# Edge-record scatter in the prepare stage: staging buffers and their copy loop replaced by unrolled indirect DMAs straight from the record tile

A Trainium2 kernel in raw Bass, reviewed for correctness before it was run.

## The reference

~~~python
import numpy as np
import jax
import jax.numpy as jnp
def _softmax(x, axis=-1):
    return jax.nn.softmax(x, axis=axis)
def _gelu(x):
    return jax.nn.gelu(x, approximate=True)
def _silu(x):
    return jax.nn.silu(x)
def _sigmoid(x):
    return jax.nn.sigmoid(x)
def _layernorm(x, axis=-1, eps=1e-05):
    m = jnp.mean(x, axis=axis, keepdims=True)
    v = jnp.var(x, axis=axis, keepdims=True)
    return (x - m) / jnp.sqrt(v + eps)
def _scatter_add(tgt, idx, src, axis=0):
    return tgt.at[idx].add(src)
def _segment_sum(src, seg, n):
    return jax.ops.segment_sum(src, seg, n)
kernel_name = 'mk_gnn_ffn_d2_gnn_r32_13c8d6'
def setup_inputs(seed: int=0):
    np.random.seed(seed)
    _w = jnp.asarray
    def _rec_inputs():
        import jax
        import jax.numpy as jnp
        _gk = jax.random.key(seed)
        x = -0.0006008 + 1.001 * jax.random.normal(jax.random.fold_in(_gk, 1), (3125, 256), jnp.float32)
        _s = jax.random.randint(jax.random.fold_in(_gk, 2), (25000,), 0, 3125, jnp.int32)
        _d = jax.random.randint(jax.random.fold_in(_gk, 3), (25000,), 0, 3125, jnp.int32)
        _loop = jnp.arange(3125, dtype=jnp.int32)
        src = jnp.concatenate([_s, _d, _loop])
        dst = jnp.concatenate([_d, _s, _loop])
        _o = jnp.argsort(dst, stable=True)
        src = src[_o]
        dst = dst[_o]
        edge_attr_16 = 0.000130101 + 1.00012 * jax.random.normal(jax.random.fold_in(_gk, 11), (53125, 16), jnp.float32)
        return (x, src, dst, edge_attr_16)
    x, src, dst, edge_attr_16 = _rec_inputs()
    def _L0_gnn_setup():
        import jax, jax.numpy as jnp
        import numpy as np
        N, NODE_DIM, EDGE_DIM, HIDDEN, E = (10000, 256, 16, 512, 10000)
        key = jax.random.key(seed)
        ks = jax.random.split(key, 12)
        def lin(kw, kb, fan_in, fan_out):
            bound = 1.0 / np.sqrt(fan_in)
            W = jax.random.uniform(kw, (fan_in, fan_out), jnp.float32, -bound, bound)
            b = jax.random.uniform(kb, (fan_out,), jnp.float32, -bound, bound)
            return (W, b)
        node_features = jax.random.normal(ks[0], (N, NODE_DIM), jnp.float32)
        edge_index = jax.random.randint(ks[1], (2, E), 0, N, jnp.int32)
        edge_features = jax.random.normal(ks[2], (E, EDGE_DIM), jnp.float32)
        mW1, mb1 = lin(ks[3], ks[4], 2 * NODE_DIM + EDGE_DIM, HIDDEN)
        mW2, mb2 = lin(ks[5], ks[6], HIDDEN, NODE_DIM)
        uW1, ub1 = lin(ks[7], ks[8], 2 * NODE_DIM, HIDDEN)
        uW2, ub2 = lin(ks[9], ks[10], HIDDEN, NODE_DIM)
        return {'node_features': node_features, 'edge_index': edge_index, 'edge_features': edge_features, 'mW1': mW1, 'mb1': mb1, 'mW2': mW2, 'mb2': mb2, 'uW1': uW1, 'ub1': ub1, 'uW2': uW2, 'ub2': ub2}
    _L0_gnn_all = _L0_gnn_setup()
    _L0_gnn_in = {k: v for k, v in _L0_gnn_all.items() if k in ('mW1', 'mb1', 'mW2', 'mb2', 'uW1', 'ub1', 'uW2', 'ub2')}
    del _L0_gnn_all
    def _L0_ffn_setup():
        import jax, jax.numpy as jnp
        import numpy as np
        B, A = (128, 8)
        IN, OUT = (256, 256)
        SH1, SH2 = (256, 128)
        EH1, EH2 = (128, 64)
        E, TOPK = (4, 2)
        def _shared_mlp(x, W1, b1, W2, b2, W3, b3):
            h = jax.nn.relu(x @ W1 + b1)
            h = jax.nn.relu(h @ W2 + b2)
            return h @ W3 + b3
        def _experts_mlp(x, eW1, eb1, eW2, eb2, eW3, eb3):
            h = jax.nn.relu(jnp.einsum('baf,efh->ebah', x, eW1) + eb1[:, None, None, :])
            h = jax.nn.relu(jnp.einsum('ebah,ehg->ebag', h, eW2) + eb2[:, None, None, :])
            o = jnp.einsum('ebag,ego->ebao', h, eW3) + eb3[:, None, None, :]
            return jnp.moveaxis(o, 0, -1)
        key = jax.random.key(seed)
        ks = jax.random.split(key, 16)
        s = 0.05
        return {'x': jax.random.normal(ks[0], (B, A, IN), jnp.float32), 'sW1': jax.random.normal(ks[1], (IN, SH1), jnp.float32) * s, 'sb1': jnp.zeros((SH1,), jnp.float32), 'sW2': jax.random.normal(ks[2], (SH1, SH2), jnp.float32) * s, 'sb2': jnp.zeros((SH2,), jnp.float32), 'sW3': jax.random.normal(ks[3], (SH2, OUT), jnp.float32) * s, 'sb3': jnp.zeros((OUT,), jnp.float32), 'eW1': jax.random.normal(ks[4], (E, IN, EH1), jnp.float32) * s, 'eb1': jnp.zeros((E, EH1), jnp.float32), 'eW2': jax.random.normal(ks[5], (E, EH1, EH2), jnp.float32) * s, 'eb2': jnp.zeros((E, EH2), jnp.float32), 'eW3': jax.random.normal(ks[6], (E, EH2, OUT), jnp.float32) * s, 'eb3': jnp.zeros((E, OUT), jnp.float32), 'gW': jax.random.normal(ks[7], (IN, E), jnp.float32) * s, 'gb': jnp.zeros((E,), jnp.float32)}
    _L0_ffn_all = _L0_ffn_setup()
    _L0_ffn_in = {k: v for k, v in _L0_ffn_all.items() if k in ('sW1', 'sb1', 'sW2', 'sb2', 'sW3', 'sb3', 'eW1', 'eb1', 'eW2', 'eb2', 'eW3', 'eb3', 'gW', 'gb')}
    del _L0_ffn_all
    def _L1_gnn_setup():
        import jax, jax.numpy as jnp
        import numpy as np
        N_NODES = 3125
        N_EDGES = 100000
        D_IN = 256
        D_HID = 256
        D_OUT = 256
        def _sage_conv(x, src, tgt, W_l, b_l, W_r):
            n = x.shape[0]
            msgs = x[src]
            agg = jax.ops.segment_sum(msgs, tgt, num_segments=n)
            deg = jax.ops.segment_sum(jnp.ones((src.shape[0],), x.dtype), tgt, num_segments=n)
            agg = agg / jnp.maximum(deg, 1.0)[:, None]
            return agg @ W_l + b_l + x @ W_r
        key = jax.random.key(seed)
        ks = jax.random.split(key, 8)
        x = jax.random.normal(ks[0], (N_NODES, D_IN), dtype=jnp.float32)
        edge_index = jax.random.randint(ks[1], (2, N_EDGES), 0, N_NODES, dtype=jnp.int64)
        s1 = 1.0 / np.sqrt(D_IN)
        s2 = 1.0 / np.sqrt(D_HID)
        return {'x': x, 'edge_index': edge_index, 'W_l1': jax.random.uniform(ks[2], (D_IN, D_HID), jnp.float32, -s1, s1), 'b1': jnp.zeros((D_HID,), jnp.float32), 'W_r1': jax.random.uniform(ks[3], (D_IN, D_HID), jnp.float32, -s1, s1), 'W_l2': jax.random.uniform(ks[4], (D_HID, D_OUT), jnp.float32, -s2, s2), 'b2': jnp.zeros((D_OUT,), jnp.float32), 'W_r2': jax.random.uniform(ks[5], (D_HID, D_OUT), jnp.float32, -s2, s2)}
    _L1_gnn_all = _L1_gnn_setup()
    _L1_gnn_in = {k: v for k, v in _L1_gnn_all.items() if k in ('W_l1', 'b1', 'W_r1', 'W_l2', 'b2', 'W_r2')}
    del _L1_gnn_all
    def _L1_ffn_setup():
        import jax, jax.numpy as jnp
        import numpy as np
        B, S, D = (8, 128, 256)
        H = 4 * D
        CAPACITY = 0.5
        key = jax.random.key(seed)
        ks = jax.random.split(key, 6)
        x = jax.random.normal(ks[0], (B, S, D), dtype=jnp.float32)
        attention_mask = jnp.zeros((B, 1, 1, S), dtype=jnp.float32)
        wr = jax.random.normal(ks[1], (D, 1), dtype=jnp.float32) * 0.02
        br = jnp.zeros((1,), dtype=jnp.float32)
        w1 = jax.random.normal(ks[2], (D, H), dtype=jnp.float32) * 0.02
        b1 = jnp.zeros((H,), dtype=jnp.float32)
        w2 = jax.random.normal(ks[3], (H, D), dtype=jnp.float32) * 0.02
        b2 = jnp.zeros((D,), dtype=jnp.float32)
        return {'x': x, 'attention_mask': attention_mask, 'wr': wr, 'br': br, 'w1': w1, 'b1': b1, 'w2': w2, 'b2': b2}
    _L1_ffn_all = _L1_ffn_setup()
    _L1_ffn_in = {k: v for k, v in _L1_ffn_all.items() if k in ('attention_mask', 'wr', 'br', 'w1', 'b1', 'w2', 'b2')}
    del _L1_ffn_all
    return {'x': x, 'src': src, 'dst': dst, 'edge_attr_16': edge_attr_16, 'L0_gnn_mW1': _L0_gnn_in['mW1'], 'L0_gnn_mb1': _L0_gnn_in['mb1'], 'L0_gnn_mW2': _L0_gnn_in['mW2'], 'L0_gnn_mb2': _L0_gnn_in['mb2'], 'L0_gnn_uW1': _L0_gnn_in['uW1'], 'L0_gnn_ub1': _L0_gnn_in['ub1'], 'L0_gnn_uW2': _L0_gnn_in['uW2'], 'L0_gnn_ub2': _L0_gnn_in['ub2'], 'L0_ffn_sW1': _L0_ffn_in['sW1'], 'L0_ffn_sb1': _L0_ffn_in['sb1'], 'L0_ffn_sW2': _L0_ffn_in['sW2'], 'L0_ffn_sb2': _L0_ffn_in['sb2'], 'L0_ffn_sW3': _L0_ffn_in['sW3'], 'L0_ffn_sb3': _L0_ffn_in['sb3'], 'L0_ffn_eW1': _L0_ffn_in['eW1'], 'L0_ffn_eb1': _L0_ffn_in['eb1'], 'L0_ffn_eW2': _L0_ffn_in['eW2'], 'L0_ffn_eb2': _L0_ffn_in['eb2'], 'L0_ffn_eW3': _L0_ffn_in['eW3'], 'L0_ffn_eb3': _L0_ffn_in['eb3'], 'L0_ffn_gW': _L0_ffn_in['gW'], 'L0_ffn_gb': _L0_ffn_in['gb'], 'L1_gnn_W_l1': _L1_gnn_in['W_l1'], 'L1_gnn_b1': _L1_gnn_in['b1'], 'L1_gnn_W_r1': _L1_gnn_in['W_r1'], 'L1_gnn_W_l2': _L1_gnn_in['W_l2'], 'L1_gnn_b2': _L1_gnn_in['b2'], 'L1_gnn_W_r2': _L1_gnn_in['W_r2'], 'L1_ffn_attention_mask': _L1_ffn_in['attention_mask'], 'L1_ffn_wr': _L1_ffn_in['wr'], 'L1_ffn_br': _L1_ffn_in['br'], 'L1_ffn_w1': _L1_ffn_in['w1'], 'L1_ffn_b1': _L1_ffn_in['b1'], 'L1_ffn_w2': _L1_ffn_in['w2'], 'L1_ffn_b2': _L1_ffn_in['b2']}
def reference(x, src, dst, edge_attr_16, L0_gnn_mW1, L0_gnn_mb1, L0_gnn_mW2, L0_gnn_mb2, L0_gnn_uW1, L0_gnn_ub1, L0_gnn_uW2, L0_gnn_ub2, L0_ffn_sW1, L0_ffn_sb1, L0_ffn_sW2, L0_ffn_sb2, L0_ffn_sW3, L0_ffn_sb3, L0_ffn_eW1, L0_ffn_eb1, L0_ffn_eW2, L0_ffn_eb2, L0_ffn_eW3, L0_ffn_eb3, L0_ffn_gW, L0_ffn_gb, L1_gnn_W_l1, L1_gnn_b1, L1_gnn_W_r1, L1_gnn_W_l2, L1_gnn_b2, L1_gnn_W_r2, L1_ffn_attention_mask, L1_ffn_wr, L1_ffn_br, L1_ffn_w1, L1_ffn_b1, L1_ffn_w2, L1_ffn_b2):
    import jax
    import jax.numpy as jnp
    def _L0_gnn_ref(node_features, edge_index, edge_features, mW1, mb1, mW2, mb2, uW1, ub1, uW2, ub2):
        import jax, jax.numpy as jnp
        import numpy as np
        N, NODE_DIM, EDGE_DIM, HIDDEN, E = (10000, 256, 16, 512, 10000)
        i_idx = edge_index[0]
        j_idx = edge_index[1]
        node_i = node_features[i_idx]
        node_j = node_features[j_idx]
        msg_input = jnp.concatenate([node_i, node_j, edge_features], axis=-1)
        h = jax.nn.relu(msg_input @ mW1 + mb1)
        messages = h @ mW2 + mb2
        aggregated = jax.ops.segment_sum(messages, i_idx, num_segments=node_features.shape[0])
        update_input = jnp.concatenate([node_features, aggregated], axis=-1)
        u = jax.nn.relu(update_input @ uW1 + ub1)
        updated = u @ uW2 + ub2
        return node_features + updated
    def _L0_ffn_ref(x, sW1, sb1, sW2, sb2, sW3, sb3, eW1, eb1, eW2, eb2, eW3, eb3, gW, gb):
        import jax, jax.numpy as jnp
        import numpy as np
        B, A = (128, 8)
        IN, OUT = (256, 256)
        SH1, SH2 = (256, 128)
        EH1, EH2 = (128, 64)
        E, TOPK = (4, 2)
        def _shared_mlp(x, W1, b1, W2, b2, W3, b3):
            h = jax.nn.relu(x @ W1 + b1)
            h = jax.nn.relu(h @ W2 + b2)
            return h @ W3 + b3
        def _experts_mlp(x, eW1, eb1, eW2, eb2, eW3, eb3):
            h = jax.nn.relu(jnp.einsum('baf,efh->ebah', x, eW1) + eb1[:, None, None, :])
            h = jax.nn.relu(jnp.einsum('ebah,ehg->ebag', h, eW2) + eb2[:, None, None, :])
            o = jnp.einsum('ebag,ego->ebao', h, eW3) + eb3[:, None, None, :]
            return jnp.moveaxis(o, 0, -1)
        all_out = _experts_mlp(x, eW1, eb1, eW2, eb2, eW3, eb3)
        shared = _shared_mlp(x, sW1, sb1, sW2, sb2, sW3, sb3)
        gates = jax.nn.softmax(x @ gW + gb, axis=-1)
        topv, topi = jax.lax.top_k(gates, TOPK)
        topw = jax.nn.softmax(topv, axis=-1)
        sel = jnp.take_along_axis(all_out, topi[:, :, None, :], axis=-1)
        gated = jnp.sum(sel * topw[:, :, None, :], axis=-1)
        return shared + gated
    def _L1_gnn_ref(x, edge_index, W_l1, b1, W_r1, W_l2, b2, W_r2):
        import jax, jax.numpy as jnp
        import numpy as np
        N_NODES = 3125
        N_EDGES = 100000
        D_IN = 256
        D_HID = 256
        D_OUT = 256
        def _sage_conv(x, src, tgt, W_l, b_l, W_r):
            n = x.shape[0]
            msgs = x[src]
            agg = jax.ops.segment_sum(msgs, tgt, num_segments=n)
            deg = jax.ops.segment_sum(jnp.ones((src.shape[0],), x.dtype), tgt, num_segments=n)
            agg = agg / jnp.maximum(deg, 1.0)[:, None]
            return agg @ W_l + b_l + x @ W_r
        src, tgt = (edge_index[0], edge_index[1])
        h = jax.nn.relu(_sage_conv(x, src, tgt, W_l1, b1, W_r1))
        logits = _sage_conv(h, src, tgt, W_l2, b2, W_r2)
        return logits
    def _L1_ffn_ref(x, attention_mask, wr, br, w1, b1, w2, b2):
        import jax, jax.numpy as jnp
        import numpy as np
        B, S, D = (8, 128, 256)
        H = 4 * D
        CAPACITY = 0.5
        b, s, d = x.shape
        weights = (jnp.einsum('bsd,do->bso', x, wr) + br)[..., 0]
        k = max(1, int(CAPACITY * s))
        kk = k - 1 if k > 1 else 1
        _, idx = jax.lax.top_k(weights, k)
        sel_idx = idx[:, :kk]
        sel = jnp.take_along_axis(x, sel_idx[:, :, None], axis=1)
        h = jax.nn.gelu(jnp.einsum('bkd,dh->bkh', sel, w1) + b1)
        y = jnp.einsum('bkh,hd->bkd', h, w2) + b2
        w_sel = jnp.take_along_axis(weights, sel_idx, axis=1)
        y = y * w_sel[..., None]
        batch_idx = jnp.arange(b)[:, None]
        processed = jnp.zeros_like(x).at[batch_idx, sel_idx].set(y)
        return processed + x
    edge_index = jnp.stack([src, dst])
    x = x + _L0_gnn_ref(_layernorm(x, axis=-1), edge_index, edge_attr_16, L0_gnn_mW1, L0_gnn_mb1, L0_gnn_mW2, L0_gnn_mb2, L0_gnn_uW1, L0_gnn_ub1, L0_gnn_uW2, L0_gnn_ub2)
    x = x + _L0_ffn_ref(_layernorm(x, axis=-1)[None], L0_ffn_sW1, L0_ffn_sb1, L0_ffn_sW2, L0_ffn_sb2, L0_ffn_sW3, L0_ffn_sb3, L0_ffn_eW1, L0_ffn_eb1, L0_ffn_eW2, L0_ffn_eb2, L0_ffn_eW3, L0_ffn_eb3, L0_ffn_gW, L0_ffn_gb)[0]
    x = x + _L1_gnn_ref(_layernorm(x, axis=-1), edge_index, L1_gnn_W_l1, L1_gnn_b1, L1_gnn_W_r1, L1_gnn_W_l2, L1_gnn_b2, L1_gnn_W_r2)
    x = x + _L1_ffn_ref(_layernorm(x, axis=-1)[None], L1_ffn_attention_mask, L1_ffn_wr, L1_ffn_br, L1_ffn_w1, L1_ffn_b1, L1_ffn_w2, L1_ffn_b2)[0]
    return x
_drawn_inputs = setup_inputs
def setup_inputs(seed=0):
    import zlib
    import numpy as np
    out = dict(_drawn_inputs(seed))
    spreads = {'L0_ffn_sb1': (0.0, 0.8),
     'L0_ffn_sb2': (0.0, 0.394),
     'L0_ffn_sb3': (0.0, 0.1),
     'L0_ffn_eb1': (0.0, 0.8),
     'L0_ffn_eb2': (0.0, 0.8),
     'L0_ffn_eb3': (0.0, 0.1),
     'L0_ffn_gb': (0.0, 0.701),
     'L1_gnn_b1': (0.0, 0.339),
     'L1_gnn_b2': (0.0, 0.1),
     'L1_ffn_b1': (0.0, 0.8),
     'L1_ffn_b2': (0.0, 0.8)}
    factors = {'edge_attr_16': 4.216,
     'L0_gnn_mb1': 5.108,
     'L0_gnn_ub1': 8.0,
     'L0_gnn_ub2': 4.384,
     'L0_ffn_eW1': 2.753,
     'L1_ffn_wr': 5.375,
     'L1_ffn_w1': 8.0,
     'L1_ffn_w2': 8.0}
    for name, (base, spread) in spreads.items():
        noise = np.random.default_rng([zlib.crc32(name.encode()), seed]).standard_normal(out[name].shape)
        drawn = base * np.exp(spread * noise) if base else spread * noise
        out[name] = jnp.asarray(drawn.astype(out[name].dtype))
    for name, factor in factors.items():
        out[name] = (out[name] * factor).astype(out[name].dtype)
    return out
~~~

## The kernel before

This version passed the check below.

Parts that the change does not touch are left out, as marked.

~~~python
from contextlib import ExitStack
import concourse.bass as bass
from concourse import mybir
ALU = mybir.AluOpType
ACT = mybir.ActivationFunctionType
AX = mybir.AxisListType
F32 = mybir.dt.float32
F32R = mybir.dt.float32r
F16 = mybir.dt.float16
BF16 = mybir.dt.bfloat16
I32 = mybir.dt.int32
U32 = mybir.dt.uint32
I16 = mybir.dt.int16
P = 128
N_NODES = 3125
D = 256
KD = D // P
HID = 512
KH = HID // P
N_EDGES = 53125
EDGE_DIM = 16
NT = -(-N_NODES // P)
NPAD = NT * P
EC = -(-N_EDGES // P)
EPAD = EC * P
GROUP = 2 * P
NG = (N_EDGES + NT * (GROUP - 1)) // GROUP
NSLOT = NG * GROUP
NCOL = 2 * NG
REC = 2 + 2 * EDGE_DIM
CH = 5
NCH = NT // CH
EPS = 1e-5
HB = 8
UNROLL = HB
TAB = EC // NT // UNROLL * UNROLL
BATCH = 8
class Names:
    pass
class Mem:
    def __init__(self, nc, ctx, prefix=""):
        self.nc, self.ctx, self.prefix, self.sems = nc, ctx, prefix, []
    def sb(self, name, shape, dt=F32):
        return self.ctx.enter_context(self.nc.sbuf_tensor(self.prefix + name, shape, dt))
    def ps(self, name, shape, dt=F32):
        return self.ctx.enter_context(self.nc.psum_tensor(self.prefix + name, shape, dt))
    def sem(self, name):
        self.sems.append(self.nc.alloc_semaphore(self.prefix + name))
        return self.sems[-1]
    def clear_sems(self):
        for sem in self.sems:
            self.nc.sync.sem_clear(sem)
            self.nc.release_semaphore(sem)
class Chain:
    def __init__(self, eng, sem):
        self.eng, self.sem, self.n = eng, sem, 0
    def link(self, ins):
        ins.then_inc(self.sem, 1)
        self.n += 1
        self.eng.wait_ge(self.sem, self.n)
def chunks(eng):
    yield 0
    with eng.Fori(1, NCH) as c:
        yield c
def load_ahead(eng, load, store, after_first=None):
    load(0)
    if after_first:
        after_first()
    load(1)
    store(0)
    with eng.Fori(1, NCH - 1) as c:
        load(c + 1)
        store(c)
    store(NCH - 1)
def wait_past(eng, sem, count):
    if not (isinstance(count, int) and count == 0):
        eng.wait_ge(sem, count)
def layer_norm_chunk(dve, done, at, x, xn, stats, small):
    for t in range(CH):
        dve.bn_stats(stats[:, t, :], x[:, t, :]).then_inc(done, 1)
    dve.wait_ge(done, at + CH)
    mean, var, rstd, diff, diff2 = (small[:, n, :] for n in range(5))
    dve.tensor_tensor(mean, stats[:, :, 1], stats[:, :, 4], ALU.add).then_inc(done, 1)
    dve.tensor_tensor(diff, stats[:, :, 1], stats[:, :, 4], ALU.subtract).then_inc(done, 1)
    dve.tensor_tensor(var, stats[:, :, 2], stats[:, :, 5], ALU.add).then_inc(done, 1)
    dve.wait_ge(done, at + CH + 3)
    dve.tensor_scalar(mean, mean, 0.5, None, ALU.mult).then_inc(done, 1)
    dve.tensor_tensor(diff2, diff, diff, ALU.mult).then_inc(done, 1)
    dve.tensor_scalar(var, var, 1.0 / D, EPS, ALU.mult, ALU.add).then_inc(done, 1)
    dve.wait_ge(done, at + CH + 6)
    dve.scalar_tensor_tensor(out=var, in0=diff2, scalar=0.25, in1=var, op0=ALU.mult, op1=ALU.add).then_inc(done, 1)
    dve.wait_ge(done, at + CH + 7)
    bits = rstd.bitcast(I32)
    dve.tensor_scalar(bits, var.bitcast(I32), 1, None, ALU.logical_shift_right).then_inc(done, 1)
    dve.wait_ge(done, at + CH + 8)
    dve.tensor_scalar(bits, bits, -1.0, float(0x5F3759DF), ALU.mult, ALU.add).then_inc(done, 1)
    for n in range(NEWTON):
        first = at + CH + 9 + 4 * n
        dve.wait_ge(done, first)
        dve.tensor_tensor(diff, rstd, rstd, ALU.mult).then_inc(done, 1)
# ... lines 101 to 105 left out
        dve.tensor_tensor(rstd, rstd, diff, ALU.mult).then_inc(done, 1)
    dve.wait_ge(done, at + CH + 9 + 4 * NEWTON)
    for t in range(CH):
        dve.tensor_scalar(xn[:, t, :], x[:, t, :], mean[:, t:t + 1], rstd[:, t:t + 1], ALU.subtract,
                          ALU.mult).then_inc(done, 1)
NEWTON = 4
LN_STEPS = 2 * CH + 9 + 4 * NEWTON
def stage_constants(nc, C):
    with ExitStack() as ctx:
        m = Mem(nc, ctx)
        s_iota, s_done = m.sem("s_iota"), m.sem("s_const")
        with nc.Block() as block:
            @block.gpsimd
            def _(pool):
                pool.iota(C.iota_i[:, :], [[1, P]], base=0, channel_multiplier=0).then_inc(s_iota, 1)
                pool.iota(C.iota_h[:, :], [[1, NCOL]], base=0, channel_multiplier=0,
                          allow_small_or_imprecise_dtypes=True).then_inc(s_iota, 1)
                pool.iota(C.part_i[:, :], [[0, 1]], base=0, channel_multiplier=1).then_inc(s_iota, 1)
            @block.vector
            def _(dve):
                step = Chain(dve, s_done)
                dve.wait_ge(s_iota, 3)
                step.link(dve.tensor_copy(C.iota_f[:, :], C.iota_i[:, :]))
                step.link(dve.tensor_copy(C.iota_b[:, :], C.iota_i[:, :]))
                step.link(dve.tensor_copy(C.part_f[:, :], C.part_i[:, :]))
                step.link(dve.tensor_scalar(C.ident[:, :], C.iota_f[:, :], C.part_f[:, 0:1], None, ALU.is_equal))
                step.link(dve.tensor_scalar(C.before[:, :], C.iota_f[:, :], C.part_f[:, 0:1], None, ALU.is_gt))
                step.link(dve.memset(C.ones[:, :], 1.0))
                step.link(dve.memset(C.zeros[:, :], 0.0))
                step.link(dve.memset(C.zeros_w[:, :], 0.0))
def stage_prepare(nc, C, A, S):
    with ExitStack() as ctx:
        m = Mem(nc, ctx)
        key = [m.sb(f"key{k}", [P, EC], I32) for k in range(2)]
        hi_i = m.sb("hi_i", [P, EC], I32)
        hi16 = [m.sb(f"hi16_{k}", [P, EC], I16) for k in range(2)]
        lo_i = m.sb("lo_i", [P, EC], I32)
        pos = m.sb("pos", [P, EC])
        pad_pos = m.sb("pad_pos", [P, EC])
        iota_c = m.sb("iota_c", [P, EC])
        slot_src = m.sb("slot_src", [P, EC], U32)
        slot_dst = m.sb("slot_dst", [P, EC], I32)
        lane, col = m.sb("lane", [P, EC]), m.sb("col", [P, EC])
        val = m.sb("val", [P, 2, EC])
        ends = m.sb("ends", [P, NT + 1])
        cnt = m.sb("cnt", [P, NT])
        grp_i = m.sb("grp_i", [P, NT], I32)
        grp = m.sb("grp", [P, NT])
        start = m.sb("start", [P, NT])
        off = m.sb("off", [P, NT])
        hit = m.sb("hit", [P, NT])
        gk_i = m.sb("gk_i", [P, 2], I32)
        gk = m.sb("gk", [P, 2])
        bkt_f = m.sb("bkt_f", [P, 2])
        bkt_i = m.sb("bkt_i", [P, 2], I32)
        recs = m.sb("recs", [P, EC, REC])
        fill = m.sb("fill", [P, 29, REC])
        stage = [m.sb(f"stage{b}", [P, BATCH, REC]) for b in range(2)]
        stage_pos = [m.sb(f"stage_pos{b}", [P, BATCH], U32) for b in range(2)]
        lane_one = [m.sb(f"lane_one{b}", [P, P], F16) for b in range(HB)]
        lane_hot = [m.sb(f"lane_hot{b}", [P, 2, P], F16) for b in range(HB)]
        col_hot = [m.sb(f"col_hot{b}", [P, NCOL], F16) for b in range(HB)]
        member = m.sb("member", [P, NT, EC], BF16)
        rank = m.sb("rank", [P, NT, EC])
        with ExitStack() as early:
            attr = Mem(nc, early).sb("attr", [P, EC * EDGE_DIM])
        xc = m.sb("xc", [P, CH, D])
        xnc = m.sb("xnc", [P, CH, D])
        xtc = m.sb("xtc", [P, KD, CH * P])
        w_pq = m.sb("w_pq", [P, 2, KD, HID])
        p_out = [m.sb(f"p_out{b}", [P, HID]) for b in range(2)]
        q_out = [m.sb(f"q_out{b}", [P, HID]) for b in range(2)]
        stats = m.sb("stats", [P, CH, 6])
        small = m.sb("small", [P, 5, CH])
        acc = [m.ps(f"acc{k}", [P, HID]) for k in range(2)]
        tr = [m.ps(f"tr{k}", [P, HID]) for k in range(2)]
        pq = [[m.ps(f"pq{h}{b}", [P, HID]) for b in range(2)] for h in range(2)]
        s_key, s_attr, s_fill, s_filled = m.sem("s_key"), m.sem("s_attr"), m.sem("s_fill"), m.sem("s_filled")
        s_padkey = m.sem("s_padkey")
        s_iota = m.sem("s_iota_c")
        s_dve = m.sem("s_dve")
        s_cnt, s_sum = m.sem("s_cnt"), m.sem("s_sum")
        s_high, s_low = m.sem("s_high"), m.sem("s_low")
        s_order = m.sem("s_order")
        s_staged = m.sem("s_staged")
        s_scat = [m.sem(f"s_scat{b}") for b in range(2)]
        s_lane, s_col, s_scaled = m.sem("s_lane"), m.sem("s_col"), m.sem("s_scaled")
        s_hot_used, s_table = m.sem("s_hot_used"), m.sem("s_table")
        s_bkt, s_bkt_out, s_bkt_in = m.sem("s_bkt"), m.sem("s_bkt_out"), m.sem("s_bkt_in")
        s_w, s_x = m.sem("s_w"), m.sem("s_x")
        s_ln = m.sem("s_ln")
        s_tr, s_xt = m.sem("s_tr"), m.sem("s_xt")
        s_pq, s_p, s_q = m.sem("s_pq"), m.sem("s_p"), m.sem("s_q")
        s_pst, s_qst = [m.sem(f"s_pst{b}") for b in range(2)], [m.sem(f"s_qst{b}") for b in range(2)]
        s_xnst, s_xtst = m.sem("s_xnst"), m.sem("s_xtst")
        s_stage = [m.sem(f"s_stage{b}") for b in range(2)]
        with nc.Block() as block:
            @block.sync
            def _(sp):
                for k, src in enumerate((A.src, A.dst)):
                    sp.dma_start(key[k][:, :], src.rearrange("(p c) -> p c", c=EC)).then_inc(s_key, 16)
                sp.dma_start(attr[:, :], A.edge_attr.rearrange("(p c) w -> p (c w)", c=EC)).then_inc(s_attr, 16)
                sp.wait_ge(s_fill, 3)
                recs_v = S.recs[0:NSLOT, :].rearrange("(n p r) w -> n p (r w)", p=P, r=29)
                for n in range(NSLOT // (29 * P)):
                    sp.dma_start(recs_v[n], fill[:, :, :].rearrange("p r w -> p (r w)")).then_inc(s_filled, 16)
                sp.wait_ge(s_low, 1)
                sp.wait_ge(s_order, 1)
                for h in range(2):
                    sp.dma_start(w_pq[:, h, :, :],
                                 A.mW1[h * D:(h + 1) * D, :].rearrange("(k p) n -> p k n", p=P)).then_inc(s_w, 16)
                sp.wait_ge(s_order, 2)
                def fill_stages(i):
                    for b in range(2):
                        at = (2 * i + b) * BATCH
                        wait_past(sp, s_scat[b], 16 * BATCH * i)
                        sp.dma_start(stage[b][:, :, :].rearrange("p c w -> p (c w)"),
                                     recs[:, bass.ds(at, BATCH), :].rearrange("p c w -> p (c w)")).then_inc(s_stage[b], 16)
                        sp.dma_start(stage_pos[b][:, :], slot_src[:, bass.ds(at, BATCH)]).then_inc(s_stage[b], 16)
                fill_stages(0)
                with sp.Fori(1, EC // (2 * BATCH)) as i:
                    fill_stages(i)
            @block.gpsimd
            def _(pool):
                pool.memset(fill[:, :, 0:1], -1.0).then_inc(s_fill, 1)
                pool.memset(fill[:, :, 1:2].bitcast(U32), 0).then_inc(s_fill, 1)
                pool.memset(fill[:, :, 2:REC], 0.0).then_inc(s_fill, 1)
                pool.iota(lo_i[:, :], [[1, EC]], base=NSLOT, channel_multiplier=0).then_inc(s_iota, 1)
                pool.iota(gk_i[:, :], [[1, 2]], base=0, channel_multiplier=2).then_inc(s_iota, 1)
                pool.wait_ge(s_attr, 16)
                pool.wait_ge(s_high, 1)
                pool.tensor_tensor(recs[:, :, 2 + EDGE_DIM:REC], attr[:, :].rearrange("p (c w) -> p c w", w=EDGE_DIM),
                                   recs[:, :, 2:2 + EDGE_DIM], ALU.subtract).then_inc(s_low, 1)
                pool.wait_ge(s_filled, 16 * (NSLOT // (29 * P)))
                with pool.Fori(0, EC // (2 * BATCH)) as i:
                    for b in range(2):
                        pool.wait_ge(s_stage[b], 32 * i + 32)
                        pool.nop(nofuse=True)
                        for j in range(BATCH):
                            pool.indirect_dma_start(
                                S.recs[:, :], bass.IndirectOffsetOnAxis(ap=stage_pos[b][:, j:j + 1], axis=0),
                                stage[b][:, j, :], None).then_inc(s_scat[b], 16)
                for b in range(2):
                    pool.wait_ge(s_scat[b], 16 * BATCH * (EC // (2 * BATCH)))
            @block.scalar
            def _(act):
                act.wait_ge(s_attr, 16)
                act.activation(recs[:, :, 2:2 + EDGE_DIM].bitcast(F32R),
                               attr[:, :].rearrange("p (c w) -> p c w", w=EDGE_DIM), ACT.Copy).then_inc(s_high, 1)
                act.wait_ge(s_bkt, 1)
                act.dma_start(S.bucket.rearrange("(p j) -> p j", j=2), bkt_i[0:NG // 2, :]).then_inc(s_bkt_out, 16)
                act.wait_ge(s_bkt_out, 16)
                act.dma_start(C.bucket[0:1, 0, :], S.bucket.rearrange("(a k) -> a k", a=1)).then_inc(s_bkt_in, 16)
                act.wait_ge(s_bkt, 2)
                act.dma_start(S.bucket2.rearrange("(p j) -> p j", j=2), bkt_i[0:NG // 2, :]).then_inc(s_bkt_out, 16)
                act.wait_ge(s_bkt_out, 32)
                act.dma_start(C.bucket[0:1, 1, :], S.bucket2.rearrange("(a k) -> a k", a=1)).then_inc(s_bkt_in, 16)
                def scaled(c, b):
                    act.wait_ge(s_lane, c + 1)
                    for k in range(2):
                        act.activation(lane_hot[b][:, k, :], lane_one[b][:, :], ACT.Copy,
                                       scale=val[:, k, bass.ds(c, 1)]).then_inc(s_scaled, 1)
                x_v = A.x.rearrange("(t p) d -> p t d", p=P)
                act.wait_ge(s_low, 1)
                for c in chunks(act):
                    wait_past(act, s_ln, LN_STEPS * c)
                    act.dma_start(xc[:, :, :], x_v[:, bass.ds(c * CH, CH), :]).then_inc(s_x, 16)
                    act.wait_ge(s_ln, LN_STEPS * c + LN_STEPS)
                    act.dma_start(S.xn.rearrange("(t p) d -> p t d", p=P)[:, bass.ds(c * CH, CH), :],
                                  xnc[:, :, :]).then_inc(s_xnst, 16)
                    wait_past(act, s_xtst, 16 * c)
                    for k in range(KD):
                        for h in range(2):
                            w = 4 * P if h == 0 else P
                            act.wait_ge(s_tr, 4 * c + 2 * k + h + 1)
                            act.activation(xtc[:, k, 4 * P * h:4 * P * h + w], tr[h][:, 0:w],
                                           ACT.Copy).then_inc(s_xt, 1)
                    act.wait_ge(s_xt, 4 * c + 4)
                    act.dma_start(S.xnT.rearrange("(k p) n -> p k n", p=P)[:, :, bass.ds(c * CH * P, CH * P)],
                                  xtc[:, :, :]).then_inc(s_xtst, 16)
                    def take_projections(t):
                        b, uses = t % 2, (CH + 1 - t % 2) // 2
                        act.wait_ge(s_pq, 2 * CH * c + 2 * t + 1)
                        wait_past(act, s_pst[b], 16 * (uses * c + t // 2))
                        act.activation(p_out[b][:, :], pq[0][b][:, :], ACT.Copy).then_inc(s_p, 1)
                        act.wait_ge(s_pq, 2 * CH * c + 2 * t + 2)
                        wait_past(act, s_qst[b], 16 * (uses * c + t // 2))
                        act.activation(q_out[b][:, :], pq[1][b][:, :], ACT.Copy).then_inc(s_q, 1)
                        act.wait_ge(s_q, CH * c + t + 1)
# ... lines 295 to 297 left out
                    for t in range(CH):
                        with act.Fori(0, TAB // UNROLL) as g:
                            for h in range(UNROLL):
                                scaled((CH * c + t) * TAB + UNROLL * g + h, h % HB)
                        if t > 0:
                            take_projections(t - 1)
                    take_projections(CH - 1)
                with act.Fori(NT * TAB // UNROLL, EC // UNROLL) as g:
                    for h in range(UNROLL):
                        scaled(UNROLL * g + h, h % HB)
# ... lines 308 to 314 left out
            def _(dve):
# ... lines 316 to 319 left out
                for k in range(2):
# ... lines 321 to 326 left out
                    if k == 0:
                        dve.tensor_copy(recs[:, :, 0], lo_i[:, :]).then_inc(s_dve, 1)
                        dve.tensor_scalar(val[:, 0, :], key[0][:, :], float(-NPAD // 2), None, ALU.add).then_inc(s_dve, 1)
                        dve.tensor_copy(recs[:, :, 1].bitcast(I32), key[1][:, :]).then_inc(s_dve, 1)
                        step.n += 4
                    else:
# ... lines 333 to 342 left out
                    step.link(dve.memset(ends[:, 0:1], 0.0))
                    step.link(dve.tensor_copy(ends[:, 1:NT + 1], rank[:, :, EC - 1]))
                    step.link(dve.tensor_tensor(cnt[:, :], ends[:, 1:NT + 1], ends[:, 0:NT], ALU.subtract))
                    dve.sem_inc(s_cnt, 1)
# ... lines 347 to 362 left out
                    step.link(dve.scalar_tensor_tensor(out=pad_pos[:, :], in0=hi16[k][:, :], scalar=float(NT),
                                                       in1=iota_c[:, :], op0=ALU.is_equal, op1=ALU.mult))
                    slot = slot_src if k == 0 else slot_dst
                    step.link(dve.tensor_tensor(slot[:, :], pos[:, :], pad_pos[:, :], ALU.add))
                    if k == 0:
                        dve.sem_inc(s_order, 2)
                    if k == 1:
                        dve.wait_ge(s_bkt_in, 16)
# ... lines 371 to 389 left out
                for c in chunks(dve):
# ... lines 391 to 394 left out
                    for t in range(CH):
                        with dve.Fori(0, TAB // UNROLL) as g:
                            for b in range(UNROLL):
                                hot((CH * c + t) * TAB + UNROLL * g + b, b % HB)
                with dve.Fori(NT * TAB // UNROLL, EC // UNROLL) as g:
                    for b in range(UNROLL):
                        hot(UNROLL * g + b, b % HB)
# ... lines 402 to 406 left out
            def _(pe):
                for k in range(2):
                    pe.wait_ge(s_cnt, k + 1)
                    pe.matmul(acc[0][:, 0:NT], C.before[:, :], cnt[:, :], start=True, stop=True)
                    pe.matmul(acc[1][:, 0:NT], C.ones[:, :], cnt[:, :], start=True, stop=True).then_inc(s_sum, 1)
                def place(c, b):
                    pe.wait_ge(s_col, c + 1)
# ... lines 414 to 422 left out
                pe.wait_ge(s_bkt, 2)
                edge_of_table(True)
                pe.sem_inc(s_hot_used, HB)
                pe.wait_ge(s_w, 32)
                for c in chunks(pe):
# ... lines 428 to 437 left out
                    for t in range(CH):
                        with pe.Fori(0, TAB // UNROLL) as g:
                            for b in range(UNROLL):
                                place((CH * c + t) * TAB + UNROLL * g + b, b % HB)
                        if t == 0:
                            pe.wait_ge(s_xt, 4 * c + 4)
                        for h, freed in enumerate((s_p, s_q)):
# ... lines 445 to 448 left out
                            last.then_inc(s_pq, 1)
                with pe.Fori(NT * TAB // UNROLL, EC // UNROLL) as g:
                    for b in range(UNROLL):
                        place(UNROLL * g + b, b % HB)
                edge_of_table(False)
def stage_edge_network(nc, C, A, S):
    with ExitStack() as ctx:
        m = Mem(nc, ctx)
        GB, TB = 4, 8
        G, T = 2 * GB, 2 * TB
        NI = NG // G
# ... lines 460 to 465 left out
        w_cat = m.sb("w_cat", [P, HID], F32R)
        rb = [m.sb(f"rb{b}", [P, GB, 2 * REC]) for b in range(2)]
        wide = [m.sb(f"wide{b}", [P, 2, P]) for b in range(2)]
        hot = [m.sb(f"hot{b}", [P, 2, P], F32R) for b in range(4)]
# ... lines 470 to 481 left out
        s_h, s_add, s_relu, s_low, s_sum, s_acc = (
            m.sem(n) for n in ("e_h", "e_add", "e_relu", "e_low", "e_sum", "e_acc"))
        recs_v = S.recs[0:NSLOT, :].rearrange("(g p j) w -> p g (j w)", p=P, j=2)
        def ahead(i, q, n):
            return (i, q + n) if q + n < G else (i + 1, q + n - G)
        def behind(i, q, n):
            return (i, q - n) if q >= n else (i - 1, q - n + G)
        def edges(i, step):
            step(0, True, False)
            with i.Fori(1, NI - 1) as it:
                step(it, False, False)
            step(NI - 1, False, True)
        with nc.Block() as block:
            @block.sync
            def _(sp):
# ... lines 497 to 504 left out
                for c in range(NCH):
                    sp.dma_start(p_hl[:, c * CH:(c + 1) * CH, 1, :].bitcast(F32), chunk(S.p, c)).then_inc(s_p[c], 16)
                with sp.Fori(1, NI) as i:
                    for b in range(2):
                        sp.wait_ge(s_add, T * i + TB * b - TB)
                        sp.dma_start(rb[b][:, :, :], recs_v[:, bass.ds(G * i + GB * b, GB), :]).then_inc(s_rec[b], 16)
            @block.gpsimd
            def _(pool):
# ... lines 513 to 517 left out
                def gathers(i, first, last):
                    for b in range(2):
                        pool.wait_ge(s_rec[b], 16 * i + 16)
                        pool.nop(nofuse=True)
                        for r in range(TB):
                            if not (first and b == 0):
                                pool.wait_ge(s_add, T * i + TB * b - TB + r + 1)
                                pool.nop(nofuse=True)
                            at = (r % 2) * REC + 1
                            pool.indirect_dma_start(
                                qg[r][:, :], None, S.q[:, :],
                                bass.IndirectOffsetOnAxis(ap=rb[b][:, r // 2, at:at + 1].bitcast(U32), axis=0)
                            ).then_inc(s_gath[r], 16)
                edges(pool, gathers)
            @block.scalar
            def _(act):
# ... lines 534 to 542 left out
                def widen(i, q):
                    b = q // GB
                    act.wait_ge(s_rec[b], 16 * i + 16)
                    src = rb[b][:, q % GB, :].rearrange("p (j w) -> p j w", w=REC)[:, :, 2:REC]
                    for h in range(2):
                        act.activation(wide[q % 2][:, :, 32 * h:32 * h + 32], src, ACT.Copy).then_inc(s_wide, 1)
# ... lines 549 to 570 left out
            def _(dve):
# ... lines 572 to 581 left out
                def one_hot(i, q):
                    b = q // GB
                    dve.wait_ge(s_rec[b], 16 * i + 16)
                    for j in range(2):
                        dve.tensor_scalar(hot[q % 4][:, j, :], C.iota_f[:, :], rb[b][:, q % GB, j * REC:j * REC + 1],
                                          None, ALU.is_equal).then_inc(s_hot, 1)
                def accumulate(i, q, bucket):
# ... lines 589 to 632 left out
            def _(pe):
# ... lines 634 to 641 left out
                def hidden(i, q, bucket, first):
                    pe.wait_ge(s_trs, 2 * (G * i + q) + 2)
                    for j in range(2):
# ... lines 645 to 651 left out
                        pe.matmul(p_h[t % 4][:, :], trs[q % 2][:, j, :], w_cat[:, :], start=False,
                                  stop=True).then_inc(s_h, 1)
                def sums(i, q, first):
                    if not (first and q < 2):
                        pe.wait_ge(s_acc, 2 * (G * i + q) - 2)
                    for j in range(2):
                        t = 2 * q + j
                        pe.wait_ge(s_relu, T * i + t + 1)
                        if j == 0:
                            pe.matmul(p_sum[q % 2][:, :], hot[q % 4][:, j, :].bitcast(F32), hb[t % 4][:, :],
                                      start=True, stop=False)
                        else:
                            pe.matmul(p_sum[q % 2][:, :], hot[q % 4][:, j, :], h_hi[q % 2][:, :],
                                      start=False, stop=False)
                            pe.wait_ge(s_low, G * i + q + 1)
                            pe.matmul(p_sum[q % 2][:, :], hot[q % 4][:, j, :], h_lo[q % 2][:, :],
                                      start=False, stop=True).then_inc(s_sum, 1)
                def body(i, first, last):
                    if first:
# ... lines 671 to 685 left out
                edges(pe, body)
def load_buckets(nc, eng, ap):
    return nc.values_load_multi_w_load_instructions(ap, engines=[eng.engine], min_val=0, max_val=NT - 1)[1]
class Banks:
    def __init__(self, m, name, n, per):
# ... lines 691 to 699 left out
HALVES = ((0, 3), (3, CH))
# ... lines 701 to 707 left out
def take_transposed(act, c, dst, tr, full, empty, blocks=KD):
    for k in range(blocks):
        for h, (a, b) in enumerate(HALVES):
            act.wait_ge(full, 2 * blocks * c + 2 * k + h + 1)
            act.activation(dst[:, k, a * P:b * P], tr[h][:, 0:(b - a) * P], ACT.Copy).then_inc(empty, 1)
def chunk(ap, c):
    return ap.rearrange("(t p) d -> p t d", p=P)[:, bass.ds(c * CH, CH), :]
def rows_on_partitions(w, p=P):
    return w.rearrange("(k p) n -> p k n", p=p)
# ... lines 717 to 720 left out
def stage_update(nc, C, A, S):
    with ExitStack() as ctx:
# ... lines 723 to 736 left out
        NA, NV = 2 * KD + 2 * KH, CH
# ... lines 738 to 746 left out
        with nc.Block() as block:
            @block.sync
            def _(sp):
                sp.dma_start(S.deg.rearrange("(t p) -> p t", p=P), C.deg_src[:, :],
                             allow_slow_non_contiguous=True).then_inc(s_deg, 16)
                def biases():
                    sp.wait_ge(s_zero, 2)
# ... lines 754 to 784 left out
            def _(act):
                act.dma_start(w2[:, :, :], rows_on_partitions(A.mW2)).then_inc(s_w, 16)
                act.dma_start(u1[:, :, :], rows_on_partitions(A.uW1)).then_inc(s_w, 16)
                act.dma_start(u2[:, :, :], rows_on_partitions(A.uW2)).then_inc(s_w, 16)
                act.dma_start(u1b[:, :], by_feature(A.ub1), allow_slow_non_contiguous=True).then_inc(s_w, 16)
                act.dma_start(u2b[:, 0, :], on_all(A.ub2)).then_inc(s_w, 16)
                for c in chunks(act):
# ... lines 792 to 816 left out
            def _(pe):
                for c in chunks(pe):
# ... lines 819 to 823 left out
                    for k in range(KD):
                        for h, (a, b) in enumerate(HALVES):
# ... lines 826 to 829 left out
                            pe.matmul(dst, b2[:, k * P:(k + 1) * P], deg[:, bass.ds((c * CH + a) * P, (b - a) * P)],
                                      start=False, stop=True).then_inc(hidden.full, 1)
                    pe.wait_ge(s_xT, 16 * c + 16)
                    for k in range(KH):
# ... lines 834 to 850 left out
def stage_experts(nc, C, A, S):
    NE, EH1, EH2 = A.eW1.shape[0], A.eW1.shape[2], A.eW2.shape[2]
    SH1, SH2 = A.sW1.shape[1], A.sW2.shape[1]
    KS = SH1 // P
    assert EH1 == P and SH2 == P and EH2 < P
    with ExitStack() as ctx:
# ... lines 857 to 871 left out
        NA, NV = 2 * (KS + 1 + 2 * NE), 1 + 3 * CH
# ... lines 873 to 877 left out
        A_GROUPS = [("s1", k) for k in range(KS)] + [("e1", e) for e in range(NE)] + [("s2", 0)] + \
                   [("e2", e) for e in range(NE)]
        GSTEPS, MIX = 23, 5 * CH
        with nc.Block() as block:
# ... lines 882 to 919 left out
            def _(act):
                for dst, src in ((w_s1[:, :, :], rows_on_partitions(A.sW1)), (w_g[:, :, :], rows_on_partitions(A.gW)),
                                 (b_g[:, 0, :], on_all(A.gb)), (b_s1[:, :], by_feature(A.sb1)),
                                 (b_e1[:, :], A.eb1.rearrange("e p -> p e")), (b_s2[:, :], by_feature(A.sb2)),
                                 (b_e2[:, :], A.eb2.rearrange("e p -> p e")), (b_s3[:, 0, :], on_all(A.sb3))):
                    act.dma_start(dst, src, allow_slow_non_contiguous=True).then_inc(s_w, 16)
                for c in chunks(act):
                    take_transposed(act, c, xT, tr, s_trf, s_tre)
# ... lines 928 to 1008 left out
            def _(pe):
                for c in chunks(pe):
# ... lines 1011 to 1016 left out
                    for t in range(CH):
                        for j in range(KD):
                            last = pe.matmul(dst[:, t * NE:(t + 1) * NE], xT[:, j, t * P:(t + 1) * P], w_g[:, j, :],
                                             start=(t == 0 and j == 0), stop=(j == KD - 1), skip_group_check=True)
                    last.then_inc(out.full, 1)
                    for n, (kind, k) in enumerate(A_GROUPS):
# ... lines 1023 to 1041 left out
                    for t in range(CH):
                        for n in range(3):
                            dst = out.to_fill(pe, c, 1 + 3 * t + n)
                            for j in range(2 if n < 2 else 1):
                                term = 2 * n + j
                                v, w = (h2[:, t * P:(t + 1) * P], w_s3[:, :]) if term == 0 else \
                                    (e2[:, term - 1, t * P:(t + 1) * P], w_e3[:, term - 1, :])
                                last = pe.matmul(dst[:, j * D:(j + 1) * D], v, w, start=(j == 0), stop=True,
                                                 skip_group_check=True)
                            last.then_inc(out.full, 1)
        m.clear_sems()
def stage_project(nc, C, A, S, layer):
    W_l = A.W_l1 if layer == 0 else A.W_l2
    with ExitStack() as ctx:
# ... lines 1056 to 1064 left out
        HSTEPS = 3 + CH
        X = 16 if layer == 0 else 1
        with nc.Block() as block:
# ... lines 1068 to 1095 left out
            def _(dve):
                def second_rows(c):
                    at = HSTEPS * c
                    dve.tensor_scalar(rdeg[:, :, :], C.nbr[:, bass.ds(c * CH, CH), D:D + 1], 1.0, None,
                                      ALU.max).then_inc(s_h, 1)
                    dve.wait_ge(s_h, at + 1)
                    dve.reciprocal(rdeg[:, :, :], rdeg[:, :, :]).then_inc(s_h, 1)
                    dve.wait_ge(s_h, at + 2)
                    wait_past(dve, s_x, c)
                    for t in range(CH):
                        tile = bass.ds(c * CH + t, 1)
                        dve.scalar_tensor_tensor(out=h[:, t, :], in0=C.nbr[:, tile, 0:D].rearrange("p a n -> p (a n)"),
                                                 scalar=rdeg[:, t, :], in1=C.z[:, tile, :].rearrange("p a n -> p (a n)"),
                                                 op0=ALU.mult, op1=ALU.add).then_inc(s_h, 1)
                    dve.wait_ge(s_h, at + 2 + CH)
                    dve.tensor_tensor(h[:, :, :], h[:, :, :], b_r[:, :, :].to_broadcast([P, CH, D]), ALU.add).then_inc(s_h, 1)
                def products(c):
# ... lines 1113 to 1120 left out
                else:
                    second_rows(0)
                    second_rows(1)
                    products(0)
                    with dve.Fori(1, NCH - 1) as c:
                        second_rows(c + 1)
                        products(c)
# ... lines 1128 to 1142 left out
def stage_neighbours(nc, C, A, S, layer):
    W_r = A.W_r1 if layer == 0 else A.W_r2
    with ExitStack() as ctx:
        m = Mem(nc, ctx, f"nbr{layer}_")
        TB, GB = 8, 4
        T, G = 2 * TB, 2 * GB
        NI = NG // G
        assert NT + 1 < NI - 1
        W = D + 2
        idx = [m.sb(f"idx{b}", [P, TB], U32) for b in range(2)]
        yg = [m.sb(f"yg{b}", [P, W]) for b in range(TB)]
        hot = [m.sb(f"hot{b}", [P, 2, P]) for b in range(4)]
# ... lines 1155 to 1162 left out
        def bodies(eng, step):
            step(0, True, False, None)
            with eng.Fori(1, NT + 1) as it:
                step(it, False, False, it - 1)
            with eng.Fori(NT + 1, NI - 1) as it:
                step(it, False, False, None)
            step(NI - 1, False, True, None)
        with nc.Block() as block:
            @block.sync
            def _(sp):
                sp.dma_start(w_r[:, :, :], rows_on_partitions(W_r)).then_inc(s_w, 16)
                xT_v = S.xT.rearrange("(k p) n -> p k n", p=P)
                sp.dma_start(xT[:, :, :], xT_v[:, :, 0:P]).then_inc(s_xT, 16)
                with sp.Fori(1, NT) as t:
                    sp.wait_ge(s_z, t)
                    sp.dma_start(xT[:, :, :], xT_v[:, :, bass.ds(t * P, P)]).then_inc(s_xT, 16)
            @block.gpsimd
            def _(pool):
                for b in range(TB):
                    pool.memset(yg[b][:, D:W], 1.0).then_inc(s_zero, 1)
                def gathers(i, first, last, tile):
                    for b in range(2):
                        pool.wait_ge(s_idx, 2 * i + b + 1)
                        pool.nop(nofuse=True)
                        for r in range(TB):
                            if not (first and b == 0) and r % 2 == 0:
# ... lines 1189 to 1260 left out
def stage_last(nc, C, A, S, out_ap):
    NHID = A.w1.shape[1]
    KF = NHID // P
    KEEP = max(1, N_NODES // 2) - 1
    with ExitStack() as ctx:
# ... lines 1266 to 1282 left out
        NA = 2 * KF
# ... lines 1284 to 1290 left out
        with nc.Block() as block:
            @block.sync
            def _(sp):
# ... lines 1294 to 1296 left out
                sp.dma_start(w1[:, :, :], rows_on_partitions(A.w1)).then_inc(s_w, 16)
                sp.dma_start(b1[:, :], by_feature(A.b1f), allow_slow_non_contiguous=True).then_inc(s_w, 16)
                sp.dma_start(w2[:, :, :], rows_on_partitions(A.w2)).then_inc(s_w, 16)
                sp.dma_start(b2[:, 0, :], on_all(A.b2f)).then_inc(s_w, 16)
# ... lines 1301 to 1310 left out
                sp.dma_start(S.route.rearrange("(t p) -> p t", p=P), route[:, :],
                             allow_slow_non_contiguous=True).then_inc(s_row, 16)
                sp.wait_ge(s_row, 16)
                sp.dma_start(row[:, :], on_all(S.route[0:N_NODES])).then_inc(s_row_in, 16)
# ... lines 1315 to 1435 left out
def build(nc, A, out):
    with ExitStack() as ctx:
        m = Mem(nc, ctx)
        C, S = Names(), Names()
# ... lines 1440 to 1453 left out
        def dram(name, shape, dt=F32):
            return nc.dram_tensor(name, shape, dt).ap()
# ... lines 1456 to 1479 left out
_INS = {"mW1": "L0_gnn_mW1", "mb1": "L0_gnn_mb1", "mW2": "L0_gnn_mW2", "mb2": "L0_gnn_mb2", "uW1": "L0_gnn_uW1",
# ... lines 1481 to 1486 left out
def kernel(**inputs):
# ... lines 1488 to 1502 left out
    for short, a in host.items():
        arrays[f"in_{short}"] = a
        setattr(A, short, nc.dram_tensor(f"in_{short}", a.shape, _mybir.dt.from_np(a.dtype), kind="ExternalInput").ap())
    out = nc.dram_tensor("out_0", (NPAD, D), F32, kind="ExternalOutput").ap()
# ... lines 1507 to 1510 left out
~~~

## The change

The scatter of edge records into `S.recs` no longer goes through two staging buffers that the sync queue refills. GpSimd waits until the slots are computed, then issues one indirect DMA per record column, taking rows from `recs[:, c, :]` and row numbers from `slot_src[:, c:c + 1]`. The loop is unrolled so that every column offset is static. This removes the staging copies, four semaphores and the handshake between the two queues, and lets all scatters run back to back.

~~~diff
--- before.py
+++ after.py
@@ -33,9 +33,8 @@
 EPS = 1e-5
 HB = 8
 UNROLL = HB
 TAB = EC // NT // UNROLL * UNROLL
-BATCH = 8
 class Names:
     pass
 class Mem:
     def __init__(self, nc, ctx, prefix=""):
@@ -159,10 +158,8 @@
         bkt_f = m.sb("bkt_f", [P, 2])
         bkt_i = m.sb("bkt_i", [P, 2], I32)
         recs = m.sb("recs", [P, EC, REC])
         fill = m.sb("fill", [P, 29, REC])
-        stage = [m.sb(f"stage{b}", [P, BATCH, REC]) for b in range(2)]
-        stage_pos = [m.sb(f"stage_pos{b}", [P, BATCH], U32) for b in range(2)]
         lane_one = [m.sb(f"lane_one{b}", [P, P], F16) for b in range(HB)]
         lane_hot = [m.sb(f"lane_hot{b}", [P, 2, P], F16) for b in range(HB)]
         col_hot = [m.sb(f"col_hot{b}", [P, NCOL], F16) for b in range(HB)]
         member = m.sb("member", [P, NT, EC], BF16)
@@ -186,10 +183,9 @@
         s_dve = m.sem("s_dve")
         s_cnt, s_sum = m.sem("s_cnt"), m.sem("s_sum")
         s_high, s_low = m.sem("s_high"), m.sem("s_low")
         s_order = m.sem("s_order")
-        s_staged = m.sem("s_staged")
-        s_scat = [m.sem(f"s_scat{b}") for b in range(2)]
+        s_scat = m.sem("s_scat")
         s_lane, s_col, s_scaled = m.sem("s_lane"), m.sem("s_col"), m.sem("s_scaled")
         s_hot_used, s_table = m.sem("s_hot_used"), m.sem("s_table")
         s_bkt, s_bkt_out, s_bkt_in = m.sem("s_bkt"), m.sem("s_bkt_out"), m.sem("s_bkt_in")
         s_w, s_x = m.sem("s_w"), m.sem("s_x")
@@ -197,9 +193,8 @@
         s_tr, s_xt = m.sem("s_tr"), m.sem("s_xt")
         s_pq, s_p, s_q = m.sem("s_pq"), m.sem("s_p"), m.sem("s_q")
         s_pst, s_qst = [m.sem(f"s_pst{b}") for b in range(2)], [m.sem(f"s_qst{b}") for b in range(2)]
         s_xnst, s_xtst = m.sem("s_xnst"), m.sem("s_xtst")
-        s_stage = [m.sem(f"s_stage{b}") for b in range(2)]
         with nc.Block() as block:
             @block.sync
             def _(sp):
                 for k, src in enumerate((A.src, A.dst)):
@@ -213,19 +208,8 @@
                 sp.wait_ge(s_order, 1)
                 for h in range(2):
                     sp.dma_start(w_pq[:, h, :, :],
                                  A.mW1[h * D:(h + 1) * D, :].rearrange("(k p) n -> p k n", p=P)).then_inc(s_w, 16)
-                sp.wait_ge(s_order, 2)
-                def fill_stages(i):
-                    for b in range(2):
-                        at = (2 * i + b) * BATCH
-                        wait_past(sp, s_scat[b], 16 * BATCH * i)
-                        sp.dma_start(stage[b][:, :, :].rearrange("p c w -> p (c w)"),
-                                     recs[:, bass.ds(at, BATCH), :].rearrange("p c w -> p (c w)")).then_inc(s_stage[b], 16)
-                        sp.dma_start(stage_pos[b][:, :], slot_src[:, bass.ds(at, BATCH)]).then_inc(s_stage[b], 16)
-                fill_stages(0)
-                with sp.Fori(1, EC // (2 * BATCH)) as i:
-                    fill_stages(i)
             @block.gpsimd
             def _(pool):
                 pool.memset(fill[:, :, 0:1], -1.0).then_inc(s_fill, 1)
                 pool.memset(fill[:, :, 1:2].bitcast(U32), 0).then_inc(s_fill, 1)
@@ -236,18 +220,15 @@
                 pool.wait_ge(s_high, 1)
                 pool.tensor_tensor(recs[:, :, 2 + EDGE_DIM:REC], attr[:, :].rearrange("p (c w) -> p c w", w=EDGE_DIM),
                                    recs[:, :, 2:2 + EDGE_DIM], ALU.subtract).then_inc(s_low, 1)
                 pool.wait_ge(s_filled, 16 * (NSLOT // (29 * P)))
-                with pool.Fori(0, EC // (2 * BATCH)) as i:
-                    for b in range(2):
-                        pool.wait_ge(s_stage[b], 32 * i + 32)
-                        pool.nop(nofuse=True)
-                        for j in range(BATCH):
-                            pool.indirect_dma_start(
-                                S.recs[:, :], bass.IndirectOffsetOnAxis(ap=stage_pos[b][:, j:j + 1], axis=0),
-                                stage[b][:, j, :], None).then_inc(s_scat[b], 16)
-                for b in range(2):
-                    pool.wait_ge(s_scat[b], 16 * BATCH * (EC // (2 * BATCH)))
+                pool.wait_ge(s_order, 2)
+                pool.nop(nofuse=True)
+                for c in range(EC):
+                    pool.indirect_dma_start(
+                        S.recs[:, :], bass.IndirectOffsetOnAxis(ap=slot_src[:, c:c + 1], axis=0),
+                        recs[:, c, :], None).then_inc(s_scat, 16)
+                pool.wait_ge(s_scat, 16 * EC)
             @block.scalar
             def _(act):
                 act.wait_ge(s_attr, 16)
                 act.activation(recs[:, :, 2:2 + EDGE_DIM].bitcast(F32R),
~~~

## The check

The check is the build for the chip, then a run in the instruction-level simulator with its race detector on. The run must end, and the outputs must be finite and agree with the reference within bounds. The ways it can end:

A. it passes
B. a data race: two accesses to the same memory (SBUF, PSUM or DRAM) that nothing orders, a PSUM bank conflict among them
C. a semaphore race: a wait that different increments can meet, or an increment or clear that is not ordered with a wait and can change what the wait sees
D. deadlock or hang: instructions wait on each other for ever, whether the build finds the cycle, the simulator stops, or the run times out
E. NaN or inf turns up in an output or on the way
F. wrong values: finite, but they differ from the reference by more than the check allows
G. a read of memory that was never written or still holds another tile's data, or an access out of bounds
H. the build refuses the kernel: no space, an operand or instruction that the hardware rules do not allow, or a check of the builder such as low-precision accumulation
I. the chip stops the program with an error

## The review, before the run

**Sizes.** `EC` is ceil(53125/128) = 416, `NG` is 232 and `NSLOT` is 59392. The old loop made 26 trips of 16 DMAs, which is also 416, so no column is lost. Each source is a [128, 34] fp32 slice and each offset a [128, 1] U32 column, the same shapes as before.

**Writers of `recs` against the new readers.** Each indirect DMA reads all 34 words of a column. Four pieces are written by three engines.
- Word 0 and word 1 come from DVE with increments on `s_dve`. `step.n += 4` makes the next `link` wait for them, and `dve.sem_inc(s_order, 2)` follows several links later. The new `pool.wait_ge(s_order, 2)` covers them. Safe.
- Words 2 to 17 come from ScalarE, which increments `s_high`. GpSimd waits on `s_high` before its subtraction. Safe.
- Words 18 to 33 come from GpSimd's own `pool.tensor_tensor(recs[:, :, 2 + EDGE_DIM:REC], ...).then_inc(s_low, 1)`. The old reader was the sync queue, which ran `sp.wait_ge(s_low, 1)` before any staging copy. The new reader is a DMA issued by GpSimd, and GpSimd never waits on `s_low`.

**Can another wait imply `s_low`?**
- `s_filled` comes from sync DMAs issued after `s_fill` reaches 3 and before sync waits on `s_low`. It does not imply it.
- `s_order` comes from DVE after the k == 0 sort. The visible inputs of that path are the keys, the iotas and PE's `s_sum`, which follows `s_cnt`. None depends on the subtraction.
- The other visible users of `s_low` are the sync queue before `w_pq` and ScalarE before loading `x`, both because those tiles reuse `attr`'s space. They reach DVE only in the layer-norm chunks, after the sort.
- Some DVE lines are not shown. DVE has no evident reason to wait on `s_low` before `slot_src`.

**Does same-engine program order suffice?** A DMA is asynchronous to the issuing engine's datapath, and `pool.nop` is no completion fence. The Trainium skill's GPSIMD Engine Reference says the completion of one Pool instruction does not hold back the next, and asks for a semaphore wait on the producer. The file follows that discipline elsewhere: ScalarE writes `xtc`, then runs `act.wait_ge(s_xt, 4 * c + 4)` before its own `dma_start` from `xtc`. In time, the subtraction (6656 elements per partition) probably ends before the sort does, so values would likely be right. A detector based on ordering would still report the pair.

**`slot_src`.** It is written by a linked DVE step before `s_order`. The old staging copy gave DVE no release signal either, so any later overwrite would already have raced. Safe.

**`S.recs` in DRAM.** The fills are complete through `pool.wait_ge(s_filled, 16 * 16)`. Scatters are now unordered over all 416 columns instead of 16, but edge slots are distinct. The 123 padding edges sit in partition 127 at columns 293 to 415 and take `iota_c` values of `NSLOT + c`, distinct per column. Safe.

**Semaphore counts.** `s_scat` receives 416 × 16 = 6656, and the only wait is for that total, so no partial count can be met by the wrong DMA. The earlier peak was 3328 on each of two semaphores. A limit between the two is not indicated.

**Outstanding DMAs.** The old handshake kept at most 16 scatters in flight. Now 416 × 128 rows are queued without a throttle. The Debugging Trainium Hangs page of the Trainium skill names descriptor overflow on the Pool queue as a hang cause, so a small chance remains if the ring is modelled without back-pressure.

**Lifetime and space.** The final wait keeps `recs` and `slot_src` alive until all reads end. Dropping the staging tiles only frees SBUF.

**Numerics.** The same bytes go to the same rows.

**Least trusted place.** The missing order between GpSimd's low-part subtraction and its own indirect DMAs reading `recs[:, c, :]`.

A 26%, B 61%, C 1%, D 4%, E 0.5%, F 2%, G 1%, H 2.5%, I 2%.

Forecast: B.

## The result

The version failed with a data race.

~~~text
RaceCondition: Single-core race (core 0)
READ(recs) without proper synchronization with prior op WRITE(recs) which is Pool instruction #14, but this READ is only synchronized with Pool instructions through #13. The current op is SDMA packets on SWDGE queue 0 (qPoolDynamic) engines 0,1,2,3,4,5,6,7,8,9,10,11,12,13,14,15 (#0 on engine 0).
Prior Instruction I-123 :  PL TensorTensor wait:S[s_high]>=1 out=[dt.float32@recs_set+18:[[14144, 128], [34, 416], [1, 16]]] in=[dt.float32@attr_set:[[6656, 128], [1, 6656]], dt.float32@recs_set+2:[[14144, 128], [34, 416], [1, 16]]] op=AluOpType.subtract  update:S[s_low]++1
Current Instruction I-129 :  PL DMACopy out=[dt.float32@recs_d_set:[[34, 59808], [1, 34]]] in=[dt.float32@recs_set:[[14144, 128], [1, 34]], dt.uint32@slot_src_set:[[416, 128], [1, 1]], R[Pool_last_index_127]] queue=qPoolDynamic mode=Copy oob_is_err=True cce_op=AluOpType.bypass single_packet=False ant_dge_precooked=False  update:S[s_scat]+=16
~~~

## The repair

A later version passed the same check. Against the failing version:

~~~diff
--- before.py
+++ after.py
@@ -215,18 +215,19 @@
                 pool.memset(fill[:, :, 1:2].bitcast(U32), 0).then_inc(s_fill, 1)
                 pool.memset(fill[:, :, 2:REC], 0.0).then_inc(s_fill, 1)
                 pool.iota(lo_i[:, :], [[1, EC]], base=NSLOT, channel_multiplier=0).then_inc(s_iota, 1)
                 pool.iota(gk_i[:, :], [[1, 2]], base=0, channel_multiplier=2).then_inc(s_iota, 1)
                 pool.wait_ge(s_attr, 16)
                 pool.wait_ge(s_high, 1)
                 pool.tensor_tensor(recs[:, :, 2 + EDGE_DIM:REC], attr[:, :].rearrange("p (c w) -> p c w", w=EDGE_DIM),
                                    recs[:, :, 2:2 + EDGE_DIM], ALU.subtract).then_inc(s_low, 1)
                 pool.wait_ge(s_filled, 16 * (NSLOT // (29 * P)))
+                pool.wait_ge(s_low, 1)
                 pool.wait_ge(s_order, 2)
                 pool.nop(nofuse=True)
                 for c in range(EC):
                     pool.indirect_dma_start(
                         S.recs[:, :], bass.IndirectOffsetOnAxis(ap=slot_src[:, c:c + 1], axis=0),
                         recs[:, c, :], None).then_inc(s_scat, 16)
                 pool.wait_ge(s_scat, 16 * EC)
             @block.scalar
             def _(act):
~~~

## Why

The fault is a missing order between two operations on the GpSimd queue. The first is the subtraction `pool.tensor_tensor(recs[:, :, 2 + EDGE_DIM:REC], ...).then_inc(s_low, 1)`, which writes words 18 to 33 of every record. The second is the new `pool.indirect_dma_start(...)`, whose source `recs[:, c, :]` covers all 34 words. Between them GpSimd waits on `s_filled` and `s_order`, and neither says anything about the subtraction.

The tool message matches these lines.
- The prior instruction is the Pool TensorTensor that waits on `s_high`, writes `recs_set+18` with the pattern [14144, 128], [34, 416], [1, 16], and increments `s_low`. The row step 14144 is 416 × 34.
- The current instruction is a DMACopy on `qPoolDynamic`. It reads `recs_set` with no offset, 34 words in each of 128 partitions, and takes its row numbers from `slot_src_set` with no offset. That is column 0, so it is the scatter with `c = 0`. The two overlap in words 18 to 33 of that column.
- The subtraction is Pool instruction #14, and the read is "only synchronized with Pool instructions through #13". The checker does not count program order on the issuing queue as an order between a Pool write and a DMA read.

The version before the change had the order through another queue. Sync ran `sp.wait_ge(s_low, 1)` before any `fill_stages` copy from `recs`. GpSimd then waited on `s_stage[b]`, and its scatters read `stage[b]`, not `recs`. Removing the staging copies removed both the reader that had waited and the path that carried that wait to GpSimd. The wait on `s_order` was moved from sync to GpSimd, but the wait on `s_low` was not.

The wait on `s_order` orders the DVE writes of words 0 and 1 and of `slot_src`. The run shows that it does not imply `s_low`. If it did, the read would have been synchronized with #14. That settles what the left-out DVE lines could have changed.

The repair adds one line, `pool.wait_ge(s_low, 1)`, before `pool.wait_ge(s_order, 2)`. Among the lines shown, the subtraction is the only instruction that increments `s_low`, and it does so once. The wait therefore passes only after all 416 columns of low words are written. It stands before the nop and the loop, so it covers every scatter. This is a cure, since it adds the missing order and does not merely hide the access. The repair changes nothing else.

The repaired version passed, so the single `s_scat` semaphore, the 416 scatters issued with no handshake and the removal of the staging tiles did not fail the check.

The evidence does not show whether the scatters would in fact have read stale words, because the run stopped at the race. It also does not show how long the subtraction takes compared with the DVE work before `s_order` reaches 2.

## On a chip

The Trainium skill's GPSIMD Engine Reference says that a Pool instruction's completion does not hold back the next one, and that a Pool instruction which reads partitions another Q7 core wrote in the preceding one needs a wait on the producer's completion semaphore. That these DMAs need the same wait on a chip would be an inference from that, and nothing shown confirms it. If a scatter started before the subtraction ended, the low words of some edge records in `S.recs` could be wrong without any error. The wait on `s_order` may delay the scatters enough to avoid this in practice, but nothing shown measures that.

## The review in hindsight

The review named the fault and chose the right letter. The deciding step was to split `recs` into four pieces by writer and to ask, for each piece, which wait of the new reader covers it. That left words 18 to 33 with "GpSimd never waits on `s_low`".

It then checked whether `s_filled` or `s_order` could stand in for the missing wait, and it rejected queue order in part by pointing to `act.wait_ge(s_xt, 4 * c + 4)` before ScalarE's own `dma_start`. The left-out DVE lines were the remaining doubt. The run settled that doubt in the review's favour. Its other main suspicion, the unthrottled run of 416 scatters, was given a small chance, and the repaired version passed with that run unchanged.

## What to carry to other kernels

When a staging copy or a hop through another queue is removed, list every wait that the removed reader made and check that the new reader makes each one or inherits it. Split the buffer by writer and name one wait for each piece. A DMA issued by an engine is not ordered after that engine's earlier compute write by queue position: wait on the semaphore which that write increments before starting the DMA.
